# A change to a kernel

A Trainium2 kernel in raw Bass. Each change is traced through the code before it is run; then its result is given, and at the end why.

## The inputs

From the reference program:

~~~python
kernel_name = 'mk_perceiver_d1_seqx_r4_138c11'
~~~

The reference program's inputs, by name, type and shape:

~~~text
x: float32 [32, 64, 256]
ctx_1024: float32 [32, 1601, 256]
L0_xattn_Wq: float32 [256, 256]
L0_xattn_bq: float32 [256]
L0_xattn_Wk: float32 [256, 256]
L0_xattn_bk: float32 [256]
L0_xattn_Wv: float32 [256, 256]
L0_xattn_bv: float32 [256]
L0_xattn_Wp: float32 [256, 256]
L0_xattn_bp: float32 [256]
L0_attn_attn_circuit_params: float32 [16, 16]
L0_attn_ffn_circuit_params: float32 [16]
L0_attn_w1: float32 [1024, 16]
L0_attn_b1: float32 [1024]
L0_attn_w2: float32 [256, 1024]
L0_attn_b2: float32 [256]
L0_attn_gamma1: float32 [256]
L0_attn_beta1: float32 [256]
L0_attn_gamma2: float32 [256]
L0_attn_beta2: float32 [256]
L0_ffn_sg: float32 [704, 256]
L0_ffn_su: float32 [704, 256]
L0_ffn_sd: float32 [256, 704]
L0_ffn_rg: float32 [7, 704, 256]
L0_ffn_ru: float32 [7, 704, 256]
L0_ffn_rd: float32 [7, 256, 704]
L0_ffn_wr: float32 [7, 256]
L0_ffn_rb: float32 [7]
~~~

## The kernel

This version passes the check below. Parts that the changes do not touch are left out, as marked.

~~~python
import numpy as np
from contextlib import ExitStack
import concourse.bass as bass
from concourse import mybir
F32 = mybir.dt.float32
F32R = mybir.dt.float32r
ALU = mybir.AluOpType
ACT = mybir.ActivationFunctionType
AX = mybir.AxisListType
P = 128
B, SQ, D = 32, 64, 256
SK = 1601
H, HD = 16, 16
# ... lines 14 to 22 left out
NH = NC * B
# ... lines 24 to 32 left out
HALF = PAIRS // NC
# ... lines 34 to 36 left out
SCALE = float(HD) ** 0.5
EPS = 1e-5
FF = 1024
FC = FF // P
# ... lines 41 to 45 left out
NG = NT // GT
# ... lines 47 to 56 left out
TWO_PI_PARTS = (6.28125, 2.0 * np.pi - 6.28125)
# ... lines 58 to 64 left out
def steps_in(h):
# ... lines 66 to 68 left out
    elif h % 2 == 0:
# ... lines 70 to 73 left out
class Chain:
    def __init__(self, eng, sem):
        self.eng, self.sem, self.n = eng, sem, 0
    def __call__(self, ins):
        self.n += 1
        ins.then_inc(self.sem, 1)
        return self.n
    def wait(self, n=None):
        self.eng.wait_ge(self.sem, self.n if n is None else n)
def attention_and_circuit(nc, ctxT, x, wq, bq, wk, bk, wv, bv, wp, rows, ident, marks, q_scr, x1_scr, x1_mv, x1_by, x1_rs, x1_ex, w1, b1, w2, wr, rb, rows_scr,
                          wgu, wd, tri, counts):
    with ExitStack() as ctx:
        sb = lambda n, s, d=F32: ctx.enter_context(nc.sbuf_tensor(n, s, d))
        ps = lambda n, s: ctx.enter_context(nc.psum_tensor(n, s, F32))
        sem = lambda n: ctx.enter_context(nc.semaphore(n))
        with ExitStack() as circuit:
            sbc = lambda n, s, d=F32: circuit.enter_context(nc.sbuf_tensor(n, s, d))
            psc = lambda n, s: circuit.enter_context(nc.psum_tensor(n, s, F32))
            x1, id_sb, row, w2_sb = sbc("f_x1", [P, NT, D]), sbc("f_id", [P, P]), sbc("f_rows", [P, 6, D]), sbc("f_w2", [P, FC, D])
            q_row, stats, mv = sbc("f_qrow", [P, 2, HD]), sbc("f_st", [P, NT, 6]), sbc("f_mv", [P, NT, 2])
# ... lines 94 to 96 left out
            ffn_row, tri_sb = sbc("f_frow", [P, D]), sbc("f_tri", [P, P])
            u, heads, t, c, a = (sbc(f"f_{n}", [P, NT, D]) for n in ("u", "hd", "t", "c", "a"))
            w1_raw = a[0:3 * HD, 8:12, :].rearrange("p a b -> p (a b)")
            w1_sb = sbc("f_w1", [P, FF], F32R)
            qx, qn, qc, q_heads, qs = (sbc(f"f_{n}", [P, NT, HD]) for n in ("qx", "qn", "qc", "qhd", "qs"))
            qt, qT = sbc("f_qt", [P, NT, 3, HD], F32R), sbc("f_qT", [P, 2, 512], F32R)
# ... lines 103 to 105 left out
            ps_h, ps_f, ps_x, ps_l, ps_q = (psc("f_psh", [P, 2, 512]), psc("f_psf", [P, 2, 512]), psc("f_psx", [P, 2, 512]),
                                            psc("f_psl", [P, 512]), psc("f_psq", [3 * HD, 512]))
# ... lines 108 to 139 left out
        inverse, o_part = sb("a_inv", [32, HALF * 4]), sb("a_op", [P, 2, 4 * SQ])
# ... lines 141 to 143 left out
        ps_s, ps_k0, ps_m, ps_o, ps_k1 = ps("a_pss", [P, HALF, 512]), ps("a_psk", [P, 512]), ps("a_psm", [P, 512]), ps("a_pso", [P, 512]), ps("a_psl", [P, 512])
        step_bank = lambda at: ps_k1 if at % 2 else ps_k0
        x_all_loaded = [sem(f"q_xl{g}") for g in range(3)]
        wq_loaded = sem("q_w_loaded")
        stat_done, aggr_done, rows_var_done, pow_done, norm_done = (
            sem("q_stat"), sem("q_aggr"), sem("q_var"), sem("q_pow"), sem("q_norm"))
        q_rows_filled, q_rows_copied, q_filled, q_ready_all, q_owned = (
            sem("q_tf"), sem("q_tc"), sem("q_qf"), sem("q_qr"), sem("q_qo"))
        q_stored, q_loaded = sem("q_st"), sem("q_ld")
        w_loaded, w_hi_done, ctx0_hi_done, ctx0_split = sem("a_wl"), sem("a_wh"), sem("a_c0"), sem("a_c0s")
        const_loaded, first_loaded, ctx_loaded, x_loaded = sem("a_cl"), sem("a_fl"), sem("a_ctxl"), sem("a_xl")
        w_split, ctx_hi_done, ctx_split, cleared, ticked = sem("a_ws"), sem("a_ch"), sem("a_cs"), sem("a_bz"), sem("a_tk")
        kv_filled, kv_copied = sem("a_kvf"), sem("a_kvc")
        s_filled, max_ready, max_turned, max_reduced, max_spread, bias_ready = (
            sem("a_sf"), sem("a_mr"), sem("a_mt"), sem("a_mre"), sem("a_ms"), sem("a_br"))
        exp_done, extra_ready, sums_ready, sums_spread, turned = sem("a_ed"), sem("a_er"), sem("a_sur"), sem("a_sus"), sem("a_tu")
        o_filled, total_filled, inverse_ready, sums_filled, o_copied, o_scaled, o_ready = (
# ... lines 161 to 167 stand in the diff
        group_of = [g for g, (_, n) in enumerate(GROUPS) for _ in range(n // 2)]
        x1_loaded = [sem(f"f_xl{g}") for g in range(len(GROUPS))]
        var_done, rstd_done, scale_set, centred = ([sem(f"f_{n}{i}") for i in range(4)] for n in ("vd", "rd", "ss", "ce"))
        rounded, reduced, zeroed, cosines = sem("f_ro"), sem("f_re"), sem("f_hz"), sem("f_co")
        w1_split, q_centred, q_angle, q_cosines, q_ready = sem("f_w1s"), sem("f_qce"), sem("f_qa"), sem("f_qc"), sem("f_qr")
        qt_filled, qt_copied, h_filled, h_copied, f_filled, f_added = sem("f_qf"), sem("f_qtc"), sem("f_hf"), sem("f_hc"), sem("f_ff"), sem("f_fa")
        x2_ready = sem("f_x2")
        xt_filled, xt_copied, l_filled, l_copied = sem("f_xf"), sem("f_xc"), sem("f_lf"), sem("f_lc")
        block = ctx.enter_context(nc.Block())
# ... lines 177 to 189 stand in the diff
            "relu.34 relu.35 relu.36 relu.37 relu.38 relu.39 relu.40 centre2.3 relu.41 relu.42 centre3.2 relu.43 relu.44 relu.45 relu.46 relu.47 centre3.3 "
            "centre2.4 copy_x.1 centre3.4 copy_x.2 copy_x.3 centre2.5 copy_x.4 copy_x.5 copy_x.6 centre3.5 copy_x.7 ")
        PE_ORDER = order(
            "weigh.0 project.0 turn_q.0 expand.0 expand.1 expand.2 expand.3 expand.4 expand.5 expand.6 expand.7 contract.0 turn_q.1 expand.8 "
            "expand.9 expand.10 expand.11 turn_q.2 expand.12 expand.13 expand.14 expand.15 expand.16 expand.17 contract.1 expand.18 expand.19 expand.20 expand.21 "
            "turn_q.3 expand.22 expand.23 expand.24 expand.25 contract.2 expand.26 expand.27 turn_q.4 expand.28 contract.3 expand.29 expand.30 turn_x.0 expand.31 "
            "turn_q.5 expand.32 contract.4 contract.5 expand.33 expand.34 expand.35 expand.36 expand.37 expand.38 expand.39 expand.40 expand.41 expand.42 "
# ... lines 197 to 203 stand in the diff
        flat = lambda z, g: z[:, tiles(g), :].rearrange("p t d -> p (t d)")
# ... lines 205 to 211 stand in the diff
        TWO_PI = float(np.nextafter(np.float32(2.0 * np.pi), np.float32(0.0)))
        tokens = lambda g: slice(g * 512, (g + 1) * 512)
        row_bank = lambda i: (ps_k0[:], ps_m[:], ps_o[:], ps_k1[:])[i % 4]
        @block.sync
        def _(sp):
            def load_ctx(n, k):
                sp.dma_start(raw[:], ctxT[n, :, k, :]).then_inc(ctx_loaded, 16)
            def load_x(i, tiles):
                sp.dma_start(x_sb[:, tiles, :], x[tiles].rearrange("t p d -> p t d")).then_inc(x_all_loaded[i], 16)
            load_x(0, slice(0, GT))
            for dst, src in ((a_id_sb[:], ident), (wq_sb, wq), (bq_sb[:], bq), (mark[:], marks)):
                sp.dma_start(dst, src).then_inc(wq_loaded, 16)
            load_x(1, slice(GT, 2 * GT))
            load_x(2, slice(2 * GT, NT))
            sp.dma_start(w_raw[:, 0], wk).then_inc(w_loaded, 16)
            sp.dma_start(w_raw[:, 1], wv).then_inc(w_loaded, 16)
            sp.dma_start(first_ctx[:, 0], ctxT[0]).then_inc(first_loaded, 16)
            for dst, src in ((bk_sb[:], bk), (bv_sb[:], bv), (wp_sb[:], wp), (bp_sb[:], rows[:, 0])):
                sp.dma_start(dst, src).then_inc(const_loaded, 16)
# ... lines 231 to 237 left out
            def period(h):
                n, k = h // 2, h % 2
                t = h // 4 - 1
                if h % 4 == 0 and t >= 0:
                    sp.wait_ge(x1_free, 16 * t + 1)
                    sp.dma_start(x_t[:], x[t]).then_inc(x_loaded, 16)
                if k == 0 and n + 2 < B:
                    sp.wait_ge(q_owned, 2 * (n + 2))
                    sp.dma_start(q_in[:].rearrange("p m s -> p (m s)"), q_scr[:, n + 2]).then_inc(q_loaded, 16)
                if n + 2 < B:
                    sp.wait_ge(ctx_split, NC * (n + 1) + k)
                    load_ctx(n + 2, k)
                if h % 4 == 1 and t >= 0:
                    sp.wait_ge(x1_summed, 2 * t + 2)
                    sp.dma_start(x1_scr[t], x_t[:]).then_inc(x1_free, 16)
            for h in range(NH - 2):
# ... lines 254 to 260 stand in the diff
            sp.wait_ge(turned, HALF * (NH - 1))
            sp.wait_ge(sums_ready, HALF * (NH - 1))
            sp.dma_start(w1_raw, w1).then_inc(loaded, 16)
            sp.wait_ge(x1_summed, 2 * NT)
            sp.dma_start(x1[:, NT - 1, :], x_t[:]).then_inc(x1_loaded[group_of[-1]], 16)
            sp.wait_ge(o_filled, 2 * B)
            for dst, src in ahead:
                sp.dma_start(dst, src).then_inc(stored, 16)
            sp.wait_ge(zeroed, HEADS_ZERO)
            sp.dma_start(rows_scr[0:P, :], heads[:, NT - 1, :]).then_inc(zero_stored, 16)
            for g in range(len(GROUPS)):
                sp.wait_ge(centred[3], g + 1)
                t0, n = GROUPS[g]
                for k in range(TOPK):
                    r0 = (1 + k * NT + t0) * P
                    sp.dma_start(rows_scr[r0:r0 + n * P, :].rearrange("(t p) d -> p t d", p=P), a[:, tiles(g), :]).then_inc(stored, 16)
            sp.wait_ge(stored, 16 * (len(ahead) + TOPK * len(GROUPS)))
        @block.gpsimd
        def _(pool):
            def ctx_high(n, k, src):
                nc.gpsimd.tensor_tensor(out=tick[:], in0=tick[:], in1=tick[:], op=ALU.mult).then_inc(ticked, 1)
                nc.gpsimd.tensor_copy(c_hi[:, n % 2, k], src).then_inc(ctx_hi_done, 1)
            def ctx_low(n, k, src):
                pool.wait_ge(ctx_hi_done, NC * (n - 1) + k + 1)
                for q in range(QK):
                    cols = slice(q * W, (q + 1) * W)
                    last = nc.gpsimd.tensor_tensor(out=c_lo[:, n % 2, k, cols], in0=src[:, cols], in1=c_hi[:, n % 2, k, cols].bitcast(F32), op=ALU.subtract)
                last.then_inc(ctx_split, 1)
            def own_queries(n):
# ... lines 290 to 296 left out
                for e in range(2):
                    nc.gpsimd.tensor_scalar(q_own[:, n % 2, :, e, :], rows_of, mark[:, e:e + 1], None, ALU.mult).then_inc(q_owned, 1)
            def less_extra(h, i):
# ... lines 300 to 304 left out
                if at > 0:
                    pool.wait_ge(sums_ready, at)
                nc.gpsimd.tensor_scalar(extra[:], probs[:, ring_slot(at), :, KG - 1], mark[:, EXTRA], None, ALU.mult).then_inc(extra_ready, 1)
                pool.wait_ge(extra_ready, at + 1)
                nc.gpsimd.tensor_tensor(out=sums[:, h % 2, :, 2 * e + r], in0=esum[:, h % 2, :, 2 * e + r], in1=extra[:], op=ALU.subtract).then_inc(sums_ready, 1)
            def spread_sums(h):
# ... lines 311 to 313 left out
                nc.gpsimd.tensor_tensor(out=sums_in[:].rearrange("p j q b -> p (j q) b"),
                                        in0=inverse[:].unsqueeze(2).to_broadcast([32, 4 * HALF, 32]),
                                        in1=mark[0:32, DIAG].unsqueeze(1).to_broadcast([32, 4 * HALF, 32]), op=ALU.mult).then_inc(sums_spread, 1)
            def gather(h):
                n, m = h // 2, h % 2
                b = n % 2
                pool.wait_ge(o_copied, h + 1)
                nc.gpsimd.tensor_tensor(out=o_part[:, h % 2, 0:P], in0=o_part[:, h % 2, 0:P], in1=o_part[:, h % 2, P:2 * P], op=ALU.mult).then_inc(o_scaled, 1)
                pool.wait_ge(o_scaled, h + 1)
                if h % 4 == 0 and h > 0:
                    pool.wait_ge(y_filled, h // 4)
                nc.gpsimd.tensor_tensor(out=oT[:, m, SQ * b:SQ * (b + 1)], in0=o_part[:, h % 2, 0:SQ], in1=o_part[:, h % 2, SQ:2 * SQ], op=ALU.add).then_inc(o_ready, 1)
# ... lines 326 to 345 left out
            def period(h):
                n, k = h // 2, h % 2
                if h > 1:
                    gather(h - 2)
# ... lines 350 to 368 left out
            nc.gpsimd.memset(x1_ex[:], -0.5).then_inc(expo_set, 1)
            def angles_by(n, span):
                pool.wait_ge(x1_summed, 2 * span.stop)
                nc.gpsimd.tensor_scalar(x1_by[:, 1, span], x1_mv[:, span, 0], -1.0 / (2.0 * np.pi), None, ALU.mult).then_inc(by_set, 1)
                nc.gpsimd.tensor_scalar(x1_rs[:, span], x1_mv[:, span, 1], EPS, None, ALU.add).then_inc(by_set, 1)
                pool.wait_ge(expo_set, 1)
                pool.wait_ge(by_set, 6 * n + 2)
                nc.gpsimd.tensor_tensor(out=x1_rs[:, span], in0=x1_rs[:, span], in1=x1_ex[:, span], op=ALU.pow).then_inc(by_set, 1)
                pool.wait_ge(by_set, 6 * n + 3)
                nc.gpsimd.tensor_scalar(x1_by[:, 0, span], x1_rs[:, span], 1.0 / (2.0 * np.pi), None, ALU.mult).then_inc(by_set, 1)
                nc.gpsimd.tensor_tensor(out=x1_by[:, 1, span], in0=x1_by[:, 1, span], in1=x1_rs[:, span], op=ALU.mult).then_inc(by_set, 1)
                pool.wait_ge(by_set, 6 * n + 5)
                nc.gpsimd.tensor_scalar(x1_by[:, 1, span], x1_by[:, 1, span], 0.25, None, ALU.add).then_inc(by_set, 1)
# ... lines 382 to 389 left out
            gather(NH - 4)
# ... lines 391 to 393 left out
            nc.gpsimd.memset(expo[:], -0.5).then_inc(expo_set, 1)
            for i in range(0, NT // 2, 4):
                nc.gpsimd.memset(heads[:, i:i + 4, :], 0.0).then_inc(zeroed, 1)
            spread_sums(NH - 3)
            less_extra(NH - 2, 2)
            for i in range(NT // 2, NT, 4):
                nc.gpsimd.memset(heads[:, i:i + 4, :], 0.0).then_inc(zeroed, 1)
            less_extra(NH - 2, 3)
            gather(NH - 3)
            less_extra(NH - 1, 0)
            pool.wait_ge(by_set, 6)
            pool.wait_ge(x1_loaded[group_of[KNOWN_IN // 2]], 16)
            pool.wait_ge(centred[0], KNOWN_IN // 2)
            for i in range(KNOWN_IN, NT - 2):
                last = nc.gpsimd.tensor_scalar(u[:, i, :], x1[:, i, :], x1_by[:, 0, i:i + 1], x1_by[:, 1, i:i + 1], ALU.mult, ALU.add)
            last.then_inc(centred[0], 1)
            less_extra(NH - 1, 1)
            spread_sums(NH - 2)
            pool.wait_ge(s_filled, HALF * HALF * NH)
            pool.wait_ge(o_filled, NC * (B - 1))
            pool.wait_ge(turned, HALF * (NH - 1))
            nc.gpsimd.memset(c[:].rearrange("p t (h d) -> p (t h) d", d=HD)[:, :, 0], 0.0).then_inc(zeroed, 1)
            less_extra(NH - 1, 2)
            less_extra(NH - 1, 3)
            gather(NH - 2)
# ... lines 419 to 431 stand in the diff
                nc.gpsimd.tensor_tensor(out=w1_sb[2 * HD:3 * HD, :], in0=w1_raw[2 * HD:, :], in1=w1_sb[2 * HD:3 * HD, :].bitcast(F32), op=ALU.subtract).then_inc(w1_split, 1)
                pool.wait_ge(w1_split, 2)
            pool.wait_ge(expo_set, 2)
# ... lines 435 to 440 stand in the diff
                    continue
                n = int(stage[-1])
                pool.wait_ge(var_done[n], g + 1)
                nc.gpsimd.tensor_tensor(out=rstd[:, tiles(g)], in0=vare[:, tiles(g)], in1=expo[:, tiles(g)], op=ALU.pow).then_inc(rstd_done[n], 1)
        @block.scalar
        def _(act):
            def exponentials(h, i, some=range(HALF)):
                at = HALF * h + i
                e, r = quads(h)[i]
                act.wait_ge(bias_ready, h + 1)
                for j in some:
                    z = probs[:, ring_slot(at), j, 0:KG]
                    at_bias = HALF * i + j
                    nc.scalar.activation(z, z, ACT.Exp, bias=bias[:, h % 2, at_bias:at_bias + 1], scale=-1.0,
                                         accum_out=esum[:, h % 2, j, 2 * e + r:2 * e + r + 1]).then_inc(exp_done, 1)
            def copy_bias(h):
# ... lines 457 to 495 left out
            def angles(i):
                if i == 0 or i == UNITS - 1:
                    act.wait_ge(by_set, 6 if i == 0 else 12)
# ... lines 499 to 553 left out
            act.wait_ge(expo_set, 1)
            act.wait_ge(kv_filled, STEPS * B)
            def centre(g, n, out, src):
# ... lines 557 to 559 left out
                cols = slice(HD if n == 1 and g < Q_FIRST else 0, D)
                for i in each(g):
                    last = nc.scalar.activation(out[:, i, cols], src[:, i, cols], ACT.Identity, bias=shift[:, i:i + 1], scale=rstd[:, i:i + 1])
                last.then_inc(centred[n], 1)
            for stage, g in ACT_ORDER:
# ... lines 565 to 567 left out
                elif stage == "table":
                    nc.scalar.activation(first_sin[:], x1_ex[:, 0:1], ACT.Sin)
                elif stage == "centre_q":
                    act.wait_ge(scale_set[1], g + 1)
                    for i in each(g):
                        last = nc.scalar.activation(a[:, i, 0:HD], t[:, i, 0:HD], ACT.Identity, bias=shift[:, i:i + 1], scale=rstd[:, i:i + 1])
                    last.then_inc(q_centred, 1)
                elif stage == "angle":
                    angles(units_to(g) - 1)
                elif stage == "cos":
                    act.wait_ge(reduced, units_to(g))
                    act.wait_ge(zeroed, C_ZERO)
                    if NT - 1 in each(g):
                        act.wait_ge(zero_stored, 16)
                    nc.scalar.activation(by_head(heads, g)[:, :, 0], by_head(t, g)[:, :, 0], ACT.Sin, scale=-TWO_PI)
                    nc.scalar.activation(by_head(c, g)[:, :, 1:HD], by_head(t, g)[:, :, 1:HD], ACT.Sin, scale=-TWO_PI).then_inc(cosines, 1)
                elif stage == "centre1":
                    centre(g, 1, a, t)
                elif stage == "q_cos":
                    act.wait_ge(q_angle, g + 1)
                    act.wait_ge(zeroed, QC_ZERO)
                    nc.scalar.activation(q_heads[:, tiles(g), 0], qn[:, tiles(g), 0], ACT.Sin, scale=-TWO_PI)
                    nc.scalar.activation(qc[:, tiles(g), 1:HD], qn[:, tiles(g), 1:HD], ACT.Sin, scale=-TWO_PI).then_inc(q_cosines, 1)
                elif stage == "exp_table":
                    nc.scalar.activation(first_exp[:], x1_ex[:, 0:1], ACT.Exp)
                elif stage == "copy_q":
# ... lines 594 to 597 left out
                    act.wait_ge(zeroed, QT_ZERO)
                    nc.scalar.copy(qT[0:3 * HD, g % 2, 0:n * P], ps_q[:, 0:n * P]).then_inc(qt_copied, 1)
                elif stage == "relu":
# ... lines 601 to 610 left out
                elif stage == "centre2":
                    centre(g, 2, a, c)
                elif stage == "centre3":
                    centre(g, 3, a, x1)
                elif stage == "copy_x":
# ... lines 616 to 620 left out
        def _(dve):
            def take_scores(h, i):
                at = HALF * h + i
                if at >= RING:
                    dve.wait_ge(sums_ready, at - RING + 1)
                    dve.wait_ge(turned, at - RING + 1)
                elif at == 0:
                    dve.wait_ge(ctx_split, NC)
                for j in range(HALF):
                    at_max = HALF * i + j
                    dve.wait_ge(s_filled, HALF * at + j + 1)
                    nc.vector.tensor_scalar(probs[:, ring_slot(at), j, 0:KG], ps_s[:, j, 0:KG], -SCALE, None,
                                            ALU.mult, ALU.min, accum_out=nmax[:, h % 2, at_max:at_max + 1]).then_inc(max_ready, 1)
# ... lines 634 to 645 left out
            def invert(h):
# ... lines 647 to 649 left out
                nc.vector.reciprocal(inverse[:], ps_s[0:32, 0, W:W + 4 * HALF]).then_inc(inverse_ready, 1)
            def residual(t):
# ... lines 652 to 668 left out
            def normalise_rows(g):
                dve.wait_ge(pow_done, g + 1)
                for t in range(GT * g, GT * (g + 1)):
                    nc.vector.tensor_scalar(x_sb[:, t, :], x_sb[:, t, :], rows_mv[:, t, 0:1], rows_rstd[:, t:t + 1],
                                            ALU.subtract, ALU.mult).then_inc(norm_done, 1)
# ... lines 674 to 700 left out
                nc.vector.tensor_copy(oT[:, m, :], bv_sb[:, m:m + 1].to_broadcast([P, P])).then_inc(bv_laid, 1)
            dve.wait_ge(bv_filled, 1)
            nc.vector.tensor_tensor(bp_sb[:], ps_o[:, D:2 * D], bp_sb[:], ALU.add).then_inc(bp_ready, 1)
            def period(h):
                for i in range(HALF):
                    taken = (h + 1, i + 1) if i < HALF - 1 else (h + 2, 0)
                    if i == 2 and h > 0:
                        if h + 1 < NH:
                            dve.wait_ge(s_filled, HALF * (HALF * (h + 1) + 3) + 1)
                        invert(h - 1)
                    if taken[0] < NH:
                        take_scores(*taken)
                    if h >= 0:
                        turn(h, i)
                    if i == 1 and h % 4 == 1 and h > 4:
                        residual(h // 4 - 1)
# ... lines 717 to 731 stand in the diff
                ch.wait()
            def sums(g, n, src):
                for i in each(g):
                    ch(nc.vector.bn_stats(out=stats[:, i, :], in_=src[:, i, :]))
                ch.wait()
                for i in each(g):
                    ch(nc.vector.bn_aggr(out=mv[:, i, :], in_=stats[:, i, :]))
                ch.wait()
                nc.vector.tensor_scalar(vare[:, tiles(g)], mv[:, tiles(g), 1], EPS, None, ALU.add).then_inc(var_done[n], 1)
            def shift_of(g, n):
                dve.wait_ge(rstd_done[n], g + 1)
                nc.vector.scalar_tensor_tensor(out=shift[:, tiles(g)], in0=mv[:, tiles(g), 0], scalar=-1.0, in1=rstd[:, tiles(g)],
                                               op0=ALU.mult, op1=ALU.mult).then_inc(scale_set[n], 1)
            def many(z, g, width=D):
                return z.unsqueeze(1).to_broadcast([P, GROUPS[g][1], width])
            for stage, g in DVE_ORDER:
                f = lambda z: flat(z, g)
                if stage == "inverse":
                    invert(NH - 1)
                elif stage == "last_rows":
                    residual(NT - 1)
                elif stage == "turns":
                    round_turns(g)
                    leave_turns(g)
                elif stage == "round":
# ... lines 757 to 769 stand in the diff
                elif stage == "residual":
                    v(nc.vector.scalar_tensor_tensor(out=f(t), in0=f(u), scalar=2.0 * np.pi, in1=f(t), op0=ALU.mult, op1=ALU.add))
                    sums(g, 1, t)
                elif stage in ("scale1", "scale2", "scale3"):
                    shift_of(g, int(stage[-1]))
                elif stage == "q_angles":
                    z = lambda y: y[:, tiles(g), :]
                    if g < Q_FIRST:
                        dve.wait_ge(q_centred, g + 1)
                    else:
                        dve.wait_ge(centred[1], g + 1)
                    v(nc.vector.tensor_tensor(z(qx), a[:, tiles(g), 0:HD], many(q_row[:, 0, :], g, HD), ALU.mult))
                    v(nc.vector.tensor_tensor(z(qx), z(qx), many(q_row[:, 1, :], g, HD), ALU.add))
                    v(nc.vector.tensor_scalar(f(qn), f(qx), ROUND, None, ALU.add))
                    nc.vector.scalar_tensor_tensor(out=f(qn), in0=f(qn), scalar=ROUND, in1=f(qx), op0=ALU.subtract, op1=ALU.subtract).then_inc(q_angle, 1)
                elif stage == "affine":
                    dve.wait_ge(centred[1], g + 1)
                    v(nc.vector.tensor_tensor(t[:, tiles(g), :], a[:, tiles(g), :], many(row[:, G1, :], g), ALU.mult))
                    affine_done[g] = ch(nc.vector.tensor_tensor(t[:, tiles(g), :], t[:, tiles(g), :], many(ffn_row[:], g), ALU.add))
                elif stage == "circuit":
                    n = GROUPS[g][1]
                    dve.wait_ge(q_cosines, g + 1)
                    v(nc.vector.tensor_tensor_scan(f(qs), f(qc), f(q_heads), 0.0, ALU.mult, ALU.add))
                    v(nc.vector.tensor_copy(qt[:, tiles(g), 0:3:2, :], qs[:, tiles(g), :].unsqueeze(2).to_broadcast([P, n, 2, HD])))
                    nc.vector.tensor_tensor(qt[:, tiles(g), 1, :], qs[:, tiles(g), :], qt[:, tiles(g), 0, :].bitcast(F32), ALU.subtract).then_inc(q_ready, 1)
                elif stage == "add":
                    ch.wait(affine_done[group_of[g]])
# ... lines 797 to 799 left out
                elif stage == "sums":
                    dve.wait_ge(f_added, units_to(g))
                    sums(g, 2, c)
                elif stage == "second":
                    dve.wait_ge(centred[2], g + 1)
                    z = lambda y: y[:, tiles(g), :]
                    v(nc.vector.tensor_tensor(z(a), z(a), many(row[:, G2, :], g), ALU.mult))
                    v(nc.vector.tensor_tensor(z(a), z(a), many(row[:, B2, :], g), ALU.add))
# ... lines 808 to 814 left out
        def _(pe):
# ... lines 816 to 877 left out
            def total(h):
                pe.wait_ge(sums_ready, HALF * (h + 1))
# ... lines 880 to 882 left out
            def spread(h):
                pe.wait_ge(sums_spread, h + 1)
                for j in range(HALF):
                    mm = nc.tensor.matmul(ps_o[32 * j:32 * j + 32, P:2 * P], mark[0:32, ONES], sums_in[:, j].rearrange("p q b -> p (q b)"), start=True, stop=True)
                mm.then_inc(sums_filled, 1)
# ... lines 888 to 932 left out
            def period(h):
# ... lines 934 to 954 left out
                for z in steps[2]:
                    step(*z)
                if h + 1 < NH:
                    spread_max(h + 1)
                if h + 2 < NH:
                    scores(h + 2, 1)
                if h > 0:
                    spread(h - 1)
                for z in steps[3]:
                    step(*z)
            for h in range(-1, NH):
                period(h)
            def idle_work(n):
                for _ in range(n):
                    nc.tensor.matmul(ps_f[:, 1, 0:D], id_sb[:], w2_sb[:, 0, :], start=True, stop=True)
            for stage, g in PE_ORDER:
# ... lines 971 to 985 stand in the diff
                    for j in range(n):
                        mm = nc.tensor.transpose(ps_q[:, j * P:(j + 1) * P], qt[:, t0 + j].rearrange("p s d -> p (s d)").bitcast(F32), id_sb[:])
                    mm.then_inc(qt_filled, 1)
                elif stage == "expand":
                    i, j, g = g, g % FC, g // FC
                    t0, n = GROUPS[g]
                    if g == 0:
                        idle_work(1)
                    if j == 0:
                        pe.wait_ge(w1_split, 2)
                        pe.wait_ge(qt_copied, g + 1)
                    if i >= 2:
                        pe.wait_ge(h_copied, i - 1)
                    nc.tensor.matmul(ps_h[:, i % 2, 0:n * P], w1_sb[:, j * P:(j + 1) * P], qT[:, g % 2, 0:n * P], start=True, stop=True).then_inc(h_filled, 1)
                elif stage == "contract":
                    at = group_of[g]
                    if g % 2 == 0 or group_of[g - 1] != at:
# ... lines 1003 to 1011 left out
                elif stage == "turn_x":
# ... lines 1013 to 1022 left out
                elif stage == "logits":
# ... lines 1024 to 1030 left out
def experts(nc, out_stored, rows_scr, ys_scr, wgu, wd, acc, id_sb, gu_raw, d_raw, tri_sb, cnt_sb, lg, out):
    with ExitStack() as ctx:
        sb = lambda n, s, d=F32: ctx.enter_context(nc.sbuf_tensor(n, s, d))
        ps = lambda n, s: ctx.enter_context(nc.psum_tensor(n, s, F32))
        sem = lambda n: ctx.enter_context(nc.semaphore(n))
# ... lines 1036 to 1067 left out
        gu_loaded, d_loaded, rows_loaded, rows_gathered = ([sem(f"e_{n}{s}") for s in range(2)] for n in ("gl", "dl", "rl", "rg"))
        dv, exp_in, exp_done, taken_ready, ranks_filled, ranks_read, ids_ready, ticked = (
            sem("e_dv"), sem("e_ei"), sem("e_ed"), sem("e_tr"), sem("e_rf"), sem("e_rr"), sem("e_ir"), sem("e_tk"))
        high_hot, high_values, low_hot_ready, value_ready, table_filled, table_split, table_ready = (
            sem("e_hh1"), sem("e_hv"), sem("e_lh"), sem("e_vr"), sem("e_tf"), sem("e_ts"), sem("e_tbr"))
        gu_hi_done, gu_split, d_hi_done, d_split = sem("e_gh"), sem("e_gs"), sem("e_dh"), sem("e_ds")
        x_filled, x_hi_done, x_split = sem("e_xf"), sem("e_xh"), sem("e_xs")
        gu_filled, silu_done, h_done, h_hi_done, h_split = sem("e_gf"), sem("e_sd"), sem("e_hd"), sem("e_hh"), sem("e_hs")
        y_filled, y_copied, y_added = sem("e_yf"), sem("e_yc"), sem("e_ya")
        y_stored = [sem(f"e_ys{s}") for s in range(2)]
        fetched_loaded, half_combined, combined, stored = [sem(f"e_ga{q}") for q in range(NG)], sem("e_hc"), sem("e_co"), out_stored
# ... lines 1079 to 1094 left out
        def _(sp):
# ... lines 1096 to 1133 left out
            for q in range(NG):
                sp.wait_ge(combined, GT * (q + 1))
                sp.wait_ge(y_added, GT * (q + 1) // BJ)
                sp.dma_start(out[GT * q:GT * (q + 1)].rearrange("t p d -> p t d"), acc[:, GT * q:GT * (q + 1), :]).then_inc(stored, 16)
            sp.wait_ge(stored, 16 * NG)
        @block.gpsimd
        def _(pool):
            def split_d(w, s, nth):
# ... lines 1142 to 1145 left out
                nc.gpsimd.tensor_tensor(out=tick[:], in0=tick[:], in1=tick[:], op=ALU.mult).then_inc(ticked, 1)
# ... lines 1147 to 1166 left out
            nc.gpsimd.tensor_tensor(out=values[:, :, 0:SLOTS], in0=values[:, :, SLOTS:].bitcast(F32),
                                    in1=iota[:, 1:1 + KT2].unsqueeze(2).to_broadcast([P, KT2, SLOTS]), op=ALU.mult).then_inc(high_values, 1)
# ... lines 1169 to 1181 left out
        def _(dve):
            ch = Chain(dve, dv)
            def v(ins):
                ch(ins)
                ch.wait()
# ... lines 1187 to 1195 left out
            def gate(b, s, c):
# ... lines 1197 to 1200 left out
                nc.vector.tensor_tensor(hidden(s, c), up, silu[0:P if c < EC - 1 else REST, c % 2, :], ALU.mult).then_inc(h_done, 1)
# ... lines 1202 to 1208 left out
            def combine(t):
                dve.wait_ge(fetched_loaded[t // GT], 16 * TOPK)
                for k in range(TOPK):
                    ins = nc.vector.scalar_tensor_tensor(out=acc[:, t, :], in0=fetched[:, t, k, :], scalar=wgt[:, k, t:t + 1],
                                                         in1=acc[:, t, :], op0=ALU.mult, op1=ALU.add)
# ... lines 1214 to 1218 left out
            def choose(k):
                v(nc.vector.tensor_reduce(best[:, k], pr[:], AX.X, ALU.max))
                v(nc.vector.tensor_tensor(hit[:], pr[:], bt(best[:, k]), ALU.is_equal))
                v(nc.vector.tensor_tensor(hit[:], hit[:], falling.unsqueeze(1).to_broadcast([P, NT, E]), ALU.mult))
                v(nc.vector.tensor_reduce(tiny[:], hit[:], AX.X, ALU.max))
                v(nc.vector.tensor_tensor(top[:, k], hit[:], bt(tiny[:]), ALU.is_equal))
            def logits():
                v(nc.vector.tensor_reduce(tiny[:], lg[:], AX.X, ALU.max))
                nc.vector.tensor_tensor(pr[:], lg[:], bt(tiny[:]), ALU.subtract).then_inc(exp_in, 1)
                ch(nc.vector.memset(one_sb[:], 1.0))
                v(nc.vector.memset(again[:], 1.0))
                ch(nc.vector.memset(again[:, :, 0], 0.0))
            def route():
# ... lines 1232 to 1234 left out
                v(nc.vector.tensor_tensor(pr[:], pr[:], bt(tiny[:]), ALU.mult))
                choose(0)
                v(nc.vector.scalar_tensor_tensor(out=pr[:], in0=top[:, 0], scalar=-2.0, in1=pr[:], op0=ALU.mult, op1=ALU.add))
                choose(1)
                nc.vector.tensor_tensor(taken[:].rearrange("p e t -> p t e"), top[:, 0], top[:, 1], ALU.add).then_inc(taken_ready, 1)
            def weights():
                v(nc.vector.tensor_tensor(tiny[:], best[:, 0], best[:, 1], ALU.add))
                v(nc.vector.reciprocal(tiny[:], tiny[:]))
                v(nc.vector.tensor_tensor(wgt[:], best[:], tiny[:].unsqueeze(1).to_broadcast([P, TOPK, NT]), ALU.mult))
            def plan_blocks():
                dve.wait_ge(ranks_filled, 1)
                before, counts = (ps_y[:, 0, i * D:i * D + NT * E].rearrange("p (e t) -> p e t", e=E) for i in range(2))
                v(nc.vector.tensor_tensor_scan(going[:].rearrange("p e t -> p (e t)"), again[:].rearrange("p e t -> p (e t)"),
                                               ps_y[:, 0, D:D + NT * E], 0.0, ALU.mult, ALU.add))
                v(nc.vector.tensor_tensor(ranks[:], going[:], counts, ALU.subtract))
                nc.vector.tensor_tensor(ranks[:], before, ranks[:], ALU.add).then_inc(ranks_read, 1)
                v(nc.vector.tensor_scalar(nblk[:], going[:, :, NT - 1], 1.0 / BR, (BR - 1.0) / BR - 0.5 + 0.5 / BR, ALU.mult, ALU.add))
                v(nc.vector.tensor_scalar(nblk[:], nblk[:], ROUND, None, ALU.add))
                v(nc.vector.tensor_scalar(nblk[:], nblk[:], ROUND, None, ALU.subtract))
                v(nc.vector.tensor_tensor_scan(last_blk[:], one_sb[:, 0:E], nblk[:], 0.0, ALU.mult, ALU.add))
                ch(nc.vector.tensor_tensor(first_blk[:], last_blk[:], nblk[:], ALU.subtract))
                v(nc.vector.tensor_tensor(past[:], last_blk[:].unsqueeze(1).to_broadcast([P, NBLK, E]),
                                          iota[:, 0:NBLK].unsqueeze(2).to_broadcast([P, NBLK, E]), ALU.is_le))
                ch(nc.vector.memset(idf[:, NBLK:NBLK + 1], 0.0))
# ... lines 1259 to 1261 left out
            def plan_places():
                dve.wait_ge(ranks_read, 1)
                v(nc.vector.tensor_scalar(first_blk[:], first_blk[:], float(BR), None, ALU.mult))
                v(nc.vector.tensor_tensor(place[:], ranks[:].rearrange("p e t -> p t e"), first_blk[:].unsqueeze(1).to_broadcast([P, NT, E]), ALU.add))
                v(nc.vector.tensor_tensor(mine[:].rearrange("p k t e -> p k (t e)"), top[:].rearrange("p k t e -> p k (t e)"),
                                          place[:].rearrange("p t e -> p (t e)").unsqueeze(1).to_broadcast([P, TOPK, NT * E]), ALU.mult))
                v(nc.vector.tensor_reduce(pos[:].rearrange("p k t -> p (k t)"), mine[:].rearrange("p k t e -> p (k t) e"), AX.X, ALU.add))
                v(nc.vector.tensor_scalar(high[:], pos[:], 1.0 / P, 0.5 / P - 0.5, ALU.mult, ALU.add))
                v(nc.vector.tensor_scalar(high[:], high[:], ROUND, None, ALU.add))
                v(nc.vector.tensor_scalar(high[:], high[:], ROUND, None, ALU.subtract))
                ch(nc.vector.scalar_tensor_tensor(out=low[:], in0=high[:], scalar=-float(P), in1=pos[:], op0=ALU.mult, op1=ALU.add))
                nc.vector.tensor_tensor(values[:, :, SLOTS:], iota[:, 0:SLOTS].unsqueeze(1).to_broadcast([P, KT2, SLOTS]),
                                        high[:].rearrange("p k t -> p (k t)").unsqueeze(2).to_broadcast([P, KT2, SLOTS]), ALU.is_equal).then_inc(high_hot, 1)
            def low_ones(z):
                c = slice(z * KT2 // 4, (z + 1) * KT2 // 4)
                if z == 0:
                    ch.wait()
                nc.vector.tensor_tensor(low_hot[:, c, :], iota.unsqueeze(1).to_broadcast([P, KT2 // 4, P]),
                                        low[:].rearrange("p k t -> p (k t)")[:, c].unsqueeze(2).to_broadcast([P, KT2 // 4, P]), ALU.is_equal).then_inc(low_hot_ready, 1)
            def read_table():
                dve.wait_ge(table_split, 1)
                v(nc.vector.scalar_tensor_tensor(out=rowf[:], in0=ps_x[:, 1, 0:SLOTS], scalar=float(P), in1=table_b[:], op0=ALU.mult, op1=ALU.add))
                v(nc.vector.tensor_scalar(spare[:], rowf[:], 0.5, None, ALU.is_lt))
                v(nc.vector.tensor_tensor(spare[:], spare[:], dump, ALU.mult))
# ... lines 1286 to 1294 left out
            def body(it):
                for s in range(2):
# ... lines 1297 to 1303 left out
                    elif b == TABLE_BLOCK + 1:
                        weights()
                    elif b == 1:
# ... lines 1307 to 1311 left out
                    elif b == 1:
# ... lines 1313 to 1319 left out
                    elif b == 1:
# ... lines 1321 to 1412 left out
        def _(pe):
# ... lines 1414 to 1445 left out
            def down(b, s):
# ... lines 1447 to 1449 left out
                elif shared(b - 2):
# ... lines 1451 to 1454 left out
                for j in range(BJ):
                    for c in range(EC):
                        if j == 0:
                            pe.wait_ge(h_split, EC * b + c + 1)
                        out, rows = ps_y[:, s, j * D:(j + 1) * D], slice(j * P, (j + 1) * P)
                        if c < EC - 1:
                            three(out, [z[:, s, c, rows] for z in (h_hi, h_lo)], [z[:, w, c, :] for z in (d_hi, d_lo)], c == 0, False)
                        else:
                            nc.tensor.matmul(out, h_hi[:, s, c, rows], d_lo[:, w, c, :], start=False, stop=False)
                            mm = nc.tensor.matmul(out, h_hi[:, s, c, rows], d_hi[:, w, c, :], start=False, stop=True)
# ... lines 1465 to 1498 left out
def build(nc, ins, out):
# ... lines 1500 to 1503 left out
    with nc.semaphore("out_stored") as out_stored, nc.sbuf_tensor("x1_mv", [P, NT, 2], F32) as x1_mv, nc.sbuf_tensor("x1_by", [P, 2, NT], F32) as x1_by, \
         nc.sbuf_tensor("x1_rs", [P, NT], F32) as x1_rs, nc.sbuf_tensor("x1_ex", [P, NT], F32) as x1_ex:
        kept = attention_and_circuit(nc, ins["ctxT"], ins["x"], ins["wq"], ins["bq"], ins["wk"], ins["bk"], ins["wv"], ins["bv"], ins["wp"],
                              ins["rows"], ins["ident"], ins["marks"], scratch("q_scr", [P, B, NC * SQ]), x1_scr, x1_mv, x1_by, x1_rs, x1_ex, ins["w1"], ins["b1"], ins["w2"], ins["wr"], ins["rb"],
                              rows_scr, ins["wgu"], ins["wd"], ins["tri"], ins["counts"])
        experts(nc, out_stored, rows_scr, ys_scr, ins["wgu"], ins["wd"], *kept, out)
def kernel(**inputs):
    import concourse.bacc as bacc
    from concourse.bass_utils import run_bass_kernel_spmd as run
    a = {k: np.asarray(v) for k, v in inputs.items()}
    chunked = lambda m: np.ascontiguousarray(m.reshape(m.shape[0] // P, P, -1).transpose(1, 0, 2))
    wide = lambda r: np.broadcast_to(r, (P,) + r.shape)
    ctx = a["ctx_1024"]
    ctx = np.concatenate([ctx[:, :SK - 1].reshape(B, QK, KG - 1, D), np.broadcast_to(ctx[:, None, SK - 1:], (B, QK, 1, D))], axis=2)
    ctx = np.pad(ctx, ((0, 0), (0, 0), (0, W - KG), (0, 0))).reshape(B, QK, KT, 32, D).transpose(0, 2, 1, 3, 4).reshape(B, SKP, D)
    at = np.arange(P)
    pad = EC * P - EI
    def gate_up(g, u):
        cut = EI - EI % P
        g, u = (np.concatenate([s[None], r]).transpose(0, 2, 1) for s, r in (g, u))
        whole = np.stack([z[:, :, :cut].reshape(NEXP, D, -1, P) for z in (g, u)], axis=3).reshape(NEXP, D, -1)
        w = np.concatenate([whole, g[:, :, cut:], u[:, :, cut:]], axis=2)
        return w.reshape(NEXP, NC, P, 2 * EI).transpose(0, 2, 1, 3)
    wd = np.concatenate([a["L0_ffn_sd"][None], a["L0_ffn_rd"]]).transpose(0, 2, 1)
    wd = np.concatenate([wd, wd[:, EI - pad:]], axis=1).reshape(NEXP, EC, P, D).transpose(0, 2, 1, 3)
    data = {
# ... lines 1530 to 1535 left out
        "rows": wide(np.stack([a["L0_xattn_bp"], a["L0_attn_gamma1"], a["L0_attn_beta1"], a["L0_attn_b2"],
                               a["L0_attn_gamma2"], a["L0_attn_beta2"]])),
        "w1": np.tile(a["L0_attn_w1"].T, (3, 1)), "b1": a["L0_attn_b1"].reshape(FC, P).T, "w2": chunked(a["L0_attn_w2"].T),
        "wr": chunked(a["L0_ffn_wr"].T), "rb": wide(a["L0_ffn_rb"]),
        "wgu": gate_up((a["L0_ffn_sg"], a["L0_ffn_rg"]), (a["L0_ffn_su"], a["L0_ffn_ru"])), "wd": wd,
        "tri": np.triu(np.ones((P, P), np.float32), 1),
        "counts": np.concatenate([wide(np.arange(P, dtype=np.float32)), np.arange(P, dtype=np.float32)[:, None],
                                  PLACES + P * np.arange(SLOTS, dtype=np.float32) + np.arange(P, dtype=np.float32)[:, None],
                                  wide(E + 1 - np.arange(E, dtype=np.float32))], axis=1),
        "ident": np.eye(P, dtype=np.float32),
        "marks": np.concatenate([(at // HD % 2)[:, None] == np.arange(2), (at % 32)[:, None] == np.arange(32), (at >= 32)[:, None],
                                 ((at % 32 < 16) | (at == 16))[:, None], np.ones((P, 32))], axis=1).astype(np.float32),
# ... lines 1548 to 1550 left out
    for name in data:
        data[name] = np.ascontiguousarray(data[name])
# ... lines 1553 to 1557 left out
~~~

## The check

Each version is built for the chip and then run in the instruction-level simulator with its race detector on. The run must end, and the outputs must be finite and agree with the reference within bounds. A version can fail by a data race, a semaphore race, a deadlock, NaN or inf, wrong values, a read of memory that it has not written, or a refusal by the build. The simulator fills memory that was never written with NaN and refuses most reads of bytes that still belong to an earlier tile.

## Change 1, to the kernel above

~~~diff
--- before.py
+++ after.py
@@ -161,7 +161,7 @@
             sem("a_of"), sem("a_tf"), sem("a_iv"), sem("a_suf"), sem("a_oc"), sem("a_os"), sem("a_or"))
         bv_laid, bv_filled, bp_ready = sem("a_bvl"), sem("a_bvf"), sem("a_bpr")
         y_filled, x1_biased, x1_ready, x1_summed, x1_free = sem("a_yf"), sem("a_xb"), sem("a_x1r"), sem("a_x1s"), sem("a_x1f")
-        loaded, by_set, expo_set, zero_stored, stored, dv = sem("f_ld"), sem("f_by"), sem("f_es"), sem("f_zs"), sem("f_st"), sem("f_dv")
+        loaded, by_set, expo_set, zero_stored, stored, consts_in, dv = sem("f_ld"), sem("f_by"), sem("f_es"), sem("f_zs"), sem("f_st"), sem("f_ci"), sem("f_dv")
         GROUPS = ((0, 2), (2, 2), (4, 4), (8, 4), (12, 2), (14, 2))
         UNITS = NT // 2
         units_to = lambda g: (GROUPS[g][0] + GROUPS[g][1]) // 2
@@ -177,13 +177,13 @@
         G1, B1, FB, G2, B2 = 1, 2, 3, 4, 5
         order = lambda text: [(s, int(i)) for s, i in (z.split(".") for z in text.split())]
         DVE_ORDER = order(
-            "inverse.0 rows.0 scan.0 residual.0 turns.3 scan.1 scale1.0 q_angles.0 residual.1 turns.4 circuit.0 turns.5 scan.2 turns.6 residual.2 last_rows.0 scale1.1 scale1.2 affine.0 "
+            "inverse.0 scan.0 residual.0 turns.3 scale1.0 scan.1 q_angles.0 residual.1 circuit.0 turns.4 turns.5 scan.2 turns.6 residual.2 last_rows.0 scale1.1 scale1.2 affine.0 "
             "q_angles.1 scan.3 circuit.1 q_angles.2 scan.4 circuit.2 residual.3 residual.4 add.0 scale1.3 sums.0 scale1.4 round.5 reduce.5 q_angles.3 q_angles.4 "
             "scan.5 circuit.3 residual.5 scale2.0 affine.1 affine.2 circuit.4 add.1 affine.3 affine.4 add.2 scale1.5 second.0 q_angles.5 sums.1 circuit.5 scale3.0 "
             "affine.5 add.3 sums.2 scale2.1 second.1 scale2.2 add.4 scale3.1 second.2 add.5 sums.3 scale3.2 scale2.3 second.3 add.6 sums.4 scale3.3 scale2.4 "
             "second.4 add.7 scale3.4 sums.5 scale2.5 second.5 scale3.5 ")
         ACT_ORDER = order(
-            "table.0 cos.0 cos.1 out.0 cos.2 centre_q.0 centre1.0 q_cos.0 cos.3 copy_q.0 cos.4 relu.0 relu.1 relu.2 relu.3 relu.4 relu.5 relu.6 "
+            "table.0 cos.0 cos.1 centre_q.0 out.0 q_cos.0 centre1.0 cos.2 cos.3 copy_q.0 cos.4 relu.0 relu.1 relu.2 relu.3 relu.4 relu.5 relu.6 "
             "relu.7 centre_q.1 centre1.1 centre1.2 q_cos.1 angle.5 copy_q.1 q_cos.2 relu.8 relu.9 relu.10 relu.11 copy_q.2 relu.12 relu.13 relu.14 relu.15 relu.16 "
             "relu.17 centre1.3 centre1.4 cos.5 q_cos.3 relu.18 relu.19 relu.20 relu.21 copy_q.3 relu.22 relu.23 relu.24 relu.25 q_cos.4 centre2.0 relu.26 relu.27 "
             "relu.28 copy_q.4 centre1.5 q_cos.5 exp_table.0 centre3.0 relu.29 relu.30 relu.31 copy_q.5 relu.32 copy_x.0 centre2.1 centre2.2 centre3.1 relu.33 "
@@ -197,7 +197,7 @@
             "contract.6 expand.43 expand.44 expand.45 expand.46 expand.47 logits.0 contract.7 turn_x.1 turn_x.2 logits.1 turn_x.3 logits.2 turn_x.4 logits.3 "
             "turn_x.5 turn_x.6 logits.4 logits.5 logits.6 turn_x.7 logits.7 ")
         POOL_ORDER = order(
-            "pow1.0 w1.0 pow1.1 pow1.2 by.0 pow1.3 pow1.4 pow2.0 pow1.5 pow3.0 pow2.1 pow2.2 pow3.1 pow3.2 pow2.3 pow3.3 pow2.4 pow3.4 pow2.5 pow3.5 ")
+            "pow1.0 w1.0 out.0 pow1.1 pow1.2 by.0 pow1.3 pow1.4 pow2.0 pow1.5 pow3.0 pow2.1 pow2.2 pow3.1 pow3.2 pow2.3 pow3.3 pow2.4 pow3.4 pow2.5 pow3.5 ")
         tiles = lambda g: slice(GROUPS[g][0], sum(GROUPS[g]))
         each = lambda g: range(GROUPS[g][0], sum(GROUPS[g]))
         unit = lambda i: slice(2 * i, 2 * i + 2)
@@ -205,7 +205,7 @@
         by_head = lambda z, g: z[:, tiles(g), :].rearrange("p t (h d) -> p (t h) d", d=HD)
         CONSTS = 4
         Q_FIRST = 2
-        HEADS_ZERO, C_ZERO, W1_ZERO, QHEADS_ZERO, QC_ZERO, QT_ZERO = 4, 5, 6, 7, 8, 9
+        HEADS_ZERO, C_ZERO, QHEADS_ZERO, QC_ZERO, QT_ZERO, W1_ZERO = 4, 5, 6, 7, 8, 9
         ANGLES_IN = {(NH - 3, 1): (0,), (NH - 3, 2): (1, 2), (NH - 3, 3): (3,), (NH - 2, 1): (4,), (NH - 2, 2): (5,)}
         TURNS_IN = {0: (0,), 1: (1,), 2: (2,), 3: ()}
         KNOWN_IN = 12
@@ -254,7 +254,7 @@
                 period(h)
             sp.wait_ge(kv_filled, STEPS * B)
             for dst, src in ((row[:], rows), (id_sb[:], ident), (b1_sb[:], b1), (w2_sb[:], w2), (wr_sb[:], wr), (rb_sb[:], rb)):
-                sp.dma_start(dst, src).then_inc(loaded, 16)
+                sp.dma_start(dst, src).then_inc(consts_in, 16)
             sp.wait_ge(x1_free, 16 * (NT - 1) + 1)
             sp.dma_start(x_t[:], x[NT - 1]).then_inc(x_loaded, 16)
             sp.dma_start(x1[:, NT - 2, :], x1_scr[NT - 2]).then_inc(x1_loaded[group_of[-1]], 16)
@@ -419,13 +419,12 @@
             add_bias(NT - 1)
             spread_sums(NH - 1)
             pool.wait_ge(turned, HALF * NH)
-            nc.gpsimd.memset(w1_sb[:].bitcast(F32), 0.0).then_inc(zeroed, 1)
             nc.gpsimd.memset(q_heads[:], 0.0).then_inc(zeroed, 1)
             nc.gpsimd.memset(qc[:, :, 0], 0.0).then_inc(zeroed, 1)
             nc.gpsimd.memset(qT[:].bitcast(F32), 0.0).then_inc(zeroed, 1)
-            gather(NH - 1)
+            nc.gpsimd.memset(w1_sb[:].bitcast(F32), 0.0).then_inc(zeroed, 1)
             def split_w1():
-                pool.wait_ge(loaded, 16 * 7)
+                pool.wait_ge(loaded, 16)
                 pool.wait_ge(zeroed, W1_ZERO)
                 nc.gpsimd.tensor_copy(w1_sb[0:3 * HD, :], w1_raw).then_inc(w1_split, 1)
                 pool.wait_ge(w1_split, 1)
@@ -435,6 +434,9 @@
             for stage, g in POOL_ORDER:
                 if stage == "w1":
                     split_w1()
+                    continue
+                if stage == "out":
+                    gather(NH - 1)
                     continue
                 if stage == "by":
                     angles_by(1, slice(NT - 2, NT))
@@ -717,15 +719,22 @@
                     if i == 2 and h + 1 < NH:
                         reduce_max(h + 1)
                     if h == NH - 1:
+                        if i == 1:
+                            rows_of_circuit()
                         for z in TURNS_IN[i]:
                             if z == 0:
                                 dve.wait_ge(s_filled, HALF * HALF * NH)
                             round_turns(z)
                             leave_turns(z)
+            ch = Chain(dve, dv)
+            def rows_of_circuit():
+                dve.wait_ge(consts_in, 16 * 6)
+                ch(nc.vector.tensor_tensor(ffn_row[:], row[:, B1, :], row[:, FB, :], ALU.add))
+                ch(nc.vector.tensor_scalar(q_row[:, 0, :], row[:, G1, 0:HD], 1.0 / (2.0 * np.pi), None, ALU.mult))
+                ch(nc.vector.tensor_scalar(q_row[:, 1, :], row[:, B1, 0:HD], 1.0 / (2.0 * np.pi), 0.25, ALU.mult, ALU.add))
             take_scores(0, 0)
             for h in range(-1, NH):
                 period(h)
-            ch = Chain(dve, dv)
             affine_done = {}
             def v(ins):
                 ch(ins)
@@ -757,13 +766,6 @@
                     round_turns(units_to(g) - 1)
                 elif stage == "reduce":
                     leave_turns(units_to(g) - 1)
-                elif stage == "rows":
-                    dve.wait_ge(loaded, 16 * 7)
-                    dve.wait_ge(sums_ready, HALF * NH)
-                    ch(nc.vector.tensor_tensor(ffn_row[:], row[:, B1, :], row[:, FB, :], ALU.add))
-                    ch(nc.vector.tensor_scalar(q_row[:, 0, :], row[:, G1, 0:HD], 1.0 / (2.0 * np.pi), None, ALU.mult))
-                    ch(nc.vector.tensor_scalar(q_row[:, 1, :], row[:, B1, 0:HD], 1.0 / (2.0 * np.pi), 0.25, ALU.mult, ALU.add))
-                    ch.wait()
                 elif stage == "scan":
                     dve.wait_ge(cosines, g + 1)
                     v(nc.vector.tensor_tensor_scan(f(t), f(c), f(heads), 0.0, ALU.mult, ALU.add))
@@ -971,15 +973,15 @@
                 if stage == "weigh":
                     total(NH - 1)
                     weigh(NH - 1)
-                    pe.wait_ge(loaded, 16 * 7)
-                    idle_work(6)
                     spread(NH - 1)
+                    pe.wait_ge(consts_in, 16 * 6)
+                    idle_work(3)
                 elif stage == "project":
                     project_out(NT - 1)
                 elif stage == "turn_q":
                     t0, n = GROUPS[g]
                     if g == 0:
-                        pe.wait_ge(loaded, 16 * 7)
+                        pe.wait_ge(consts_in, 16 * 6)
                     pe.wait_ge(q_ready, g + 1)
                     if g > 0:
                         pe.wait_ge(qt_copied, g)
~~~

### Trace

1. The hunks, in order.
 - Semaphore `consts_in` ("f_ci") is added.
 - `DVE_ORDER` drops `rows.0` and moves `scale1.0`, `circuit.0` and `turns.4`.
 - `ACT_ORDER` puts `centre_q.0` before `out.0`, and `q_cos.0`, `centre1.0` before `cos.2`.
 - `POOL_ORDER` gains `out.0` after `w1.0`.
 - The zero thresholds are renumbered.
 - Six constant loads count on `consts_in`.
 - The `w1_sb` memset moves last, `gather(NH - 1)` moves into stage `out`, and `split_w1` waits for `loaded` at 16.
 - `rows_of_circuit` runs in DVE period NH-1 at `i == 1`, and `ch` is made earlier.
 - PE waits use `consts_in`, and `idle_work` goes from 6 to 3 and after `spread`.

2. Load counts. The constants tuple has six entries (`row`, `id_sb`, `b1_sb`, `w2_sb`, `wr_sb`, `rb_sb`), so `consts_in` ends at 96 and every waiter asks for `16 * 6`. Only `sp.dma_start(w1_raw, w1).then_inc(loaded, 16)` remains on `loaded` in print, and Pool asks for 16. The Trainium skill's DMA page says only the full increment means all data landed; both waits ask for the full sum. Any `loaded` wait in omitted lines cannot be judged.

3. Zero counts. Heads: `range(0, 8, 4)` gives 2 and `range(8, 16, 4)` gives 2, so 4. Column 0 of `c` gives 5, `q_heads` 6, `qc` 7, `qT` 8, `w1_sb` 9. The new constants read HEADS 4, C 5, QHEADS 6, QC 7, QT 8, W1 9. `q_cos` waits 7, which covers both q buffers; `copy_q` waits 8; `split_w1` waits 9 before its copy. All match.

4. Can DVE hang on `consts_in` inside period 63? With B = 32 and NC = 2, NH = 64. SP must finish periods 0 to 61. At h = 61, t = 14, it waits for `x1_summed` 30, which `residual(14)` feeds at DVE h = 61, i = 1, earlier than h = 63. Then SP waits `kv_filled, STEPS * B`. By DVE period 63 all scores have been taken, so all keys are projected; the last value steps are on PE, and its step schedule is omitted. The printed PE calls do not wait on anything DVE does after `rows_of_circuit` before those steps, apart from `turned` waits that may stand in omitted code. No cycle is visible.

5. Python names. `ch` is bound before `rows_of_circuit`, and both are bound before the loop calls `period`. `v` is not used in the helper. The three instructions raise `dv` to 3.

6. The removed `ch.wait()` in `rows`: does a reader of `q_row` still wait? `scan.0` calls `v`, which waits for the full chain count, so `dv` is at least 4 before `q_angles.0`. `ffn_row` is read in `affine.0`, later still. Closed.

7. The removed `dve.wait_ge(sums_ready, HALF * NH)` once protected later writes over attention buffers. `inverse.0` still comes first in `DVE_ORDER`; `invert(NH - 1)` reads what PE's `total(NH - 1)` writes, and that begins with `pe.wait_ge(sums_ready, HALF * (h + 1))`. The three lines of `invert` that would name the wait are omitted, but reading `ps_s` needs it. Hence `scan.0` and `turns.3` remain behind all 256 sums.
 The rows themselves now run before that. Their buffers `q_row` and `ffn_row` stand between `w2_sb`, loaded after `kv_filled` alone, and `u`, whose tiles 12 and 13 Pool fills before `less_extra(NH - 1, 1)`. Nothing printed places live data there, though the attention layout is omitted.

8. PE. `idle_work` writes `ps_f[:, 1]`. By the allocations `ps_h` takes banks 0-1 and `ps_f` 2-3; under the attention names bank 3 is `ps_s[:, 3]` if HALF is 4. Its last DVE read is the final `take_scores`; `total(NH - 1)` waits for 256 sums, made from exponentials that followed those reads. `inverse` reads bank 0 and the idle matmuls write bank 3. `spread` writes `ps_o`, another bank. Operands `id_sb` and `w2_sb` are loaded by the wait just before. No collision.

9. Cycle test for the tail. ACT `cos.0` needs `reduced` 1 and `zeroed` 5. DVE `scan.0`, `residual.0` give `var_done[1]` 1; Pool `pow1.0` gives `rstd_done[1]`; DVE `turns.3` then `scale1.0`; ACT `centre_q.0`. Pool reaches `pow1.0` after `spread_sums(NH - 1)`, which needs `inverse.0`. ACT `out.0` needs PE's `spread(NH - 1)`, fed by that same Pool stage. Pool `w1.0` then `out.0` runs `gather(NH - 1)` with `o_copied` 64; PE `project.0` follows, then `last_rows.0`. SP's w1 load precedes its `x1_summed, 2 * NT` wait, so `w1.0` does not depend on `last_rows`. No cycle.

10. Cross-stage counts. `scan.1` needs `cosines` 2 from `cos.1`, before `centre_q.0` on ACT. `circuit.0` needs `q_cos.0`, which needs `q_angles.0`, earlier on DVE. `cos.2` needs `reduced` units 4, given by turns 0 to 3. `cos.3` needs 6 units: turns 4 and 5 follow `circuit.0`, whose `q_cos.0` precedes `cos.3`. `scan.2` needs `cos.2`. All advance.

11. Overlays newly exposed. Formerly `pow1.0` followed `gather(NH - 1)`, so `a[:, 0:2, 0:HD]`, `qx`, `qn`, `qs` and `qt` were written after the last output copy. Now `a[:, 0:2, 0:HD]`, `qx` and `qn` can be written before it. Do they cover `o_part`, `sums_in`, `mark` or weigh operands?
 - `w1_sb`, `q_heads`, `qc` and `qT` surround the small q buffers and were already memset before that gather, gated on `turned`.
 - `oT` was read by `project.0` unordered with `circuit.0` even before.
 - For `a`, tiles 8 to 11 are loaded with `w1_raw` after `turned, HALF * (NH - 1)`, without the last weighing, and all of `c` lies just below with only `o_filled` 62. A live block would have to fit in the 8 KiB between.
 Unlikely, but the allocation lines are left out.

12. Same-group hazards on `a`. For g = 0, `centre1` starts at column HD, so it leaves the queries of `centre_q.0` alone. `shift` and `rstd` are sliced per group, so an early `scale1.0` does not touch `residual.1`. `w1_raw` is split before `h_filled` can advance, hence before `centre1.3`.

13. Weighing. Counters and order all close. The riskiest accesses are the early `centre_q.0` and q-buffer writes over old attention memory; the neighbouring memsets and the `turned, HALF * NH` wait before `pow1.0` speak for dead memory there. A pass is forecast, with a data race as the residual risk.

Verdict before the run: it passes the check (chance of passing: 77 in 100).

### Result

The version passed the check.

## Why change 1 passed

A near version failed with a semaphore race:

~~~text
SemaphoreRace: DVE (I-10286) waits for semaphore $158 f_ld >= 96, which can be met by SP (I-319) (incremented it to 16), SP (I-320) (incremented it to 32), SP (I-321) (incremented it to 48), SP (I-322) (incremented it to 64), SP (I-323) (incremented it to 80), SP (I-324) (incremented it to 96) and also by SP (I-320) (incremented it to 32), SP (I-321) (incremented it to 48), SP (I-322) (incremented it to 64), SP (I-323) (incremented it to 80), SP (I-324) (incremented it to 96), SP (I-330) (incremented it to 112): on hardware the wait may pass after either.
~~~

From that version to this one (the hunks that bear on the fault; 2 others are left out):

~~~diff
--- before.py
+++ after.py
@@ -162,5 +162,5 @@
         bv_laid, bv_filled, bp_ready = sem("a_bvl"), sem("a_bvf"), sem("a_bpr")
         y_filled, x1_biased, x1_ready, x1_summed, x1_free = sem("a_yf"), sem("a_xb"), sem("a_x1r"), sem("a_x1s"), sem("a_x1f")
-        loaded, by_set, expo_set, zero_stored, stored, dv = sem("f_ld"), sem("f_by"), sem("f_es"), sem("f_zs"), sem("f_st"), sem("f_dv")
+        loaded, by_set, expo_set, zero_stored, stored, consts_in, dv = sem("f_ld"), sem("f_by"), sem("f_es"), sem("f_zs"), sem("f_st"), sem("f_ci"), sem("f_dv")
         GROUPS = ((0, 2), (2, 2), (4, 4), (8, 4), (12, 2), (14, 2))
         UNITS = NT // 2
@@ -255,5 +255,5 @@
             sp.wait_ge(kv_filled, STEPS * B)
             for dst, src in ((row[:], rows), (id_sb[:], ident), (b1_sb[:], b1), (w2_sb[:], w2), (wr_sb[:], wr), (rb_sb[:], rb)):
-                sp.dma_start(dst, src).then_inc(loaded, 16)
+                sp.dma_start(dst, src).then_inc(consts_in, 16)
             sp.wait_ge(x1_free, 16 * (NT - 1) + 1)
             sp.dma_start(x_t[:], x[NT - 1]).then_inc(x_loaded, 16)
@@ -425,5 +425,5 @@
             nc.gpsimd.memset(w1_sb[:].bitcast(F32), 0.0).then_inc(zeroed, 1)
             def split_w1():
-                pool.wait_ge(loaded, 16 * 7)
+                pool.wait_ge(loaded, 16)
                 pool.wait_ge(zeroed, W1_ZERO)
                 nc.gpsimd.tensor_copy(w1_sb[0:3 * HD, :], w1_raw).then_inc(w1_split, 1)
@@ -729,5 +729,5 @@
             ch = Chain(dve, dv)
             def rows_of_circuit():
-                dve.wait_ge(loaded, 16 * 6)
+                dve.wait_ge(consts_in, 16 * 6)
                 ch(nc.vector.tensor_tensor(ffn_row[:], row[:, B1, :], row[:, FB, :], ALU.add))
                 ch(nc.vector.tensor_scalar(q_row[:, 0, :], row[:, G1, 0:HD], 1.0 / (2.0 * np.pi), None, ALU.mult))
~~~

The delicate place is the wait in `rows_of_circuit`, which now sits inside DVE period 63 at `i == 1`. SP issues six constant loads, and later the load of `w1_raw`. In the near version all seven counted on `f_ld`, and DVE waited for 96 of 112. The message lists two ways to meet that wait: I-319 to I-324, or I-320 to I-324 with I-330, which is likely the `w1_raw` load. In the second set I-319, likely the load of `row`, is missing, and DVE reads `row` next.

Nothing holds I-330 behind the DVE wait or behind the six increments that it counts. SP issues it after `turned` and `sums_ready` reach `HALF * (NH - 1)`, and neither depends on `rows_of_circuit`. The Trainium skill's DMA page supports the message: completion is not FIFO per issuing engine, and another in-flight DMA's increments on a shared semaphore can fill the count early.

In this version `then_inc(consts_in, 16)` takes exactly six increments, and DVE and PE wait for all 96. `then_inc(loaded, 16)` on the `w1_raw` load is the only printed increment left on `loaded`, and Pool waits for 16. The old kernel was safe on one semaphore because its printed waits asked for `16 * 7`, the full total. The deciding rule, from message and page, is that a wait must not be reachable by a different subset of increments.

The trace in hindsight. The forecast was right. Step 2 decided it: six increments make 96 on `consts_in`, one makes 16 on `loaded`, and each wait takes the full sum. It did not spell out the mixed-total hazard that the split removes.

Step 11 is false where it says "all of `c` lies just below with only `o_filled` 62". The printed memset touches only column 0 of each head, and it also waits for `s_filled` at `HALF * HALF * NH` and `turned` at `HALF * (NH - 1)`.

Steps 4, 7, 9 and 11 rested partly on left-out lines: the PE value steps, the waits of `invert` and `spread_sums`, and the attention layout. The pass settles the hang and overlay doubts in the simulator only; a chip was not run.

To carry over. When a wait is moved earlier and asks for only part of a semaphore's DMA increments, check whether a later DMA on that semaphore is ordered neither after the wait nor after the increments that it counts; if so, the count does not show which loads have landed.
